# Graph-mixed nucleus attention, layer norms and two graph convolutions

A Trainium2 kernel in raw Bass, and a series of changes to it. Each change is traced through the code, then its result is given.

The kernel works on 26 row tiles of 128 nodes: two attention steps, each with an adjacency product per tile, followed by three more passes over the adjacency for the normalised graph convolutions. The sync engine streams half-row chunks of the adjacency into `a32`, moves rows out and back, and issues the DMA transposes. The scalar and vector engines split fp32 operands into high and low fp16 parts, and the tensor engine multiplies those parts into PSUM accumulators. The vector engine takes logits, finds the nucleus threshold, normalises and evacuates PSUM, while the gpsimd engine builds constants and column sums. Semaphores counted per row or chunk order the engines among each other, and `v.drain()` orders dependent vector operations.

## The inputs

The reference program's inputs, by name, type and shape:

~~~text
x: float32 [3327, 256]
adj: float32 [3327, 3327]
L0_gnn_W1: float32 [256, 64]
L0_gnn_W2: float32 [64, 64]
L0_gnn_W3: float32 [256, 64]
L0_gnn_U1: float32 [2, 256, 256]
L0_gnn_U2: float32 [2, 256, 256]
L0_gnn_U3: float32 [2, 256, 256]
L0_gnn_gamma: float32 [256]
L0_gnn_beta: float32 [256]
L2_gnn_W: float32 [256]
L3_gnn_weight: float32 [256, 256]
L3_gnn_bias: float32 [256]
~~~

## The kernel

This version passes the check below. Parts that the changes do not touch are left out, as marked.

~~~python
from contextlib import ExitStack
import concourse.bass as bass
from concourse import mybir
F32, F16, I32 = mybir.dt.float32, mybir.dt.float16, mybir.dt.int32
ALU = mybir.AluOpType
ACT = mybir.ActivationFunctionType
AX = mybir.AxisListType
P = 128
N = 3327
T = (N + P - 1) // P
NP = T * P
D = 256
DK = 64
HALF = T // 2
CH = HALF * P
LC = 512
NLC = (NP + LC - 1) // LC
STEPS = 2
LN_EPS = 1e-5
P_NUC = 0.9
SCALE_A = 256.0
SCALE_P = 4096.0
SCALE_U = 64.0
T_LOW, T_HIGH = 2.5e-5, 1.1
BISECT = (7, 10)
SEG = 13
SEGW = NP // SEG
SORTED = 32
EXACT = 44
def graph_kernel(nc, x, adj_t, adj_n, W1, W2, W3, U1, U2, U3, gamma, beta, wl2, wl3, bias, out):
    ctx = ExitStack()
    with ctx:
        def sb(name, shape, dt=F32):
            return ctx.enter_context(nc.sbuf_tensor(name, shape, dt))
        def sem(name):
            return ctx.enter_context(nc.semaphore(name))
        def dram(name, shape, dt):
            return nc.dram_tensor(name, shape, dt, kind="Internal").ap()
# ... lines 39 to 101 left out
            "negmax Z c mid F g hi base s8 t Ft part unres q1 Zk rz lo g2 negt gl cnt deg inv".split())}
        eps = sb("eps", [P, 1])
        def psum(name, cols=LC):
            return ctx.enter_context(nc.psum_tensor(name, [P, cols], F32))
        lg = [psum(f"lg{i}") for i in range(3)]
        accs = [psum("acc0"), psum("acc1")]
        acc_p = psum("acc_p")
        acc_z = psum("acc_z")
        acc_x = psum("acc_x")
        sp_steps = sem("sp_steps")
        x_in, w_in, u_in = sem("x_in"), sem("w_in"), sem("u_in")
        consts_made = sem("consts_made")
        wq_hi, wq_split, u_hi, u_lo = sem("wq_hi"), sem("wq_split"), sem("u_hi"), sem("u_lo")
        var_ready, std_ready = sem("var_ready"), sem("std_ready")
        relu_ready, m0_hi, m0_lo = sem("relu_ready"), sem("m0_hi"), sem("m0_lo")
        h_out = sem("h_out")
        xt_in, m0_in = sem("xt_in"), sem("m0_in")
        prj_ready, prj_taken = sem("prj_ready"), sem("prj_taken")
        logit_ready, logit_taken = sem("logit_ready"), sem("logit_taken")
        negmax_ready, exp_done = sem("negmax_ready"), sem("exp_done")
        kept_ready, ph_done, pl_done = sem("kept_ready"), sem("ph_done"), sem("pl_done")
        pth_in, ptl_in = sem("pth_in"), sem("ptl_in")
        attn_ready, attn_taken = sem("attn_ready"), sem("attn_taken")
        a_in = [sem("a_in0"), sem("a_in1")]
        hi_done, lo_done, col_done = sem("hi_done"), sem("lo_done"), sem("col_done")
        chunk_used = sem("chunk_used")
        s_taken = sem("s_taken")
        fb_made = sem("fb_made")
        xa_out = sem("xa_out")
        h_in, y_made, y_out = sem("h_in"), sem("y_made"), sem("y_out")
        ut_in, z_ready = sem("ut_in"), sem("z_ready")
        cnt_taken, root_ready = sem("cnt_taken"), sem("root_ready")
        op_made, op_t = sem("op_made"), sem("op_t")
        g_ready, g_made = sem("g_ready"), sem("g_made")
        row_made, row_out = sem("row_made"), sem("row_out")
        def wait(eng, s, v):
            if not (isinstance(v, int) and v <= 0):
                eng.wait_ge(s, v)
        def dma_wait(sp, s, v):
            wait(sp, s, v)
            if not isinstance(v, int):
                sp.sem_inc(sp_steps, 1)
        def chunk(pass_no, i, b):
            return 2 * T * pass_no + 2 * i + b
        def rows(d, i):
            return d[bass.ts(i, P), :]
        def tiles(d):
            return d.rearrange("(t p) c -> p t c", p=P)
        wst = e[:, 0:5 * P]
        ust = pt[:, :, :, :].rearrange("p s t c -> p (s t c)").bitcast(F32)[:, 0:12 * D]
        block = ctx.enter_context(nc.Block())
        @block.sync
        def _(sp):
            def load_a(pass_no, i, b):
                g = chunk(pass_no, i, b)
                src = adj_n if pass_no == 4 else adj_t
                dma_wait(sp, hi_done, g - 1)
                dma_wait(sp, lo_done, g - 1)
                if pass_no == 0:
                    dma_wait(sp, col_done, g - 1)
                elif pass_no == 1 and isinstance(i, int) and i == 0:
                    dma_wait(sp, col_done, 2 * T)
                sp.dma_start(a32[:, b, :], src[i, :, b, :]).then_inc(a_in[b], 16)
            sp.dma_start(xr, tiles(x)).then_inc(x_in, 16)
            w5 = wst.rearrange("p (a c) -> p a c", a=5)
            for dup in range(2):
                half = slice(dup * DK, (dup + 1) * DK)
                sp.dma_start(w5[:, 0:2, half], W1.rearrange("(d p) c -> p d c", p=P)).then_inc(w_in, 16)
                sp.dma_start(w5[:, 2:4, half], W3.rearrange("(d p) c -> p d c", p=P)).then_inc(w_in, 16)
                sp.dma_start(w5[0:DK, 4, half], W2).then_inc(w_in, 16)
                sp.dma_start(w5[DK:P, 4, half], W2).then_inc(w_in, 16)
            for dst, src in ((gam, gamma), (bet, beta), (w2r, wl2), (bia, bias)):
                sp.dma_start(dst[:, :], src.partition_broadcast(P)).then_inc(w_in, 16)
            sp.dma_start(w3_s[:, :, :], wl3.rearrange("(d p) c -> p d c", p=P)).then_inc(w_in, 16)
            for s in range(STEPS):
                for n, U in enumerate((U1, U2, U3)):
                    first = (3 * s + n) * 2 * D
                    sp.dma_start(ust[:, first:first + 2 * D].rearrange("p (d c) -> p d c", d=2),
                                 U[s].rearrange("(d p) c -> p d c", p=P)).then_inc(u_in, 16)
            for b in range(2):
                load_a(0, 0, b)
            dma_wait(sp, m0_lo, 1)
            sp.dma_start(tiles(d_h), xr).then_inc(h_out, 16)
            sp.dma_start(tiles(dx_h), m0h[:, :, 0:D]).then_inc(h_out, 16)
            sp.dma_start(tiles(dx_l), m0l[:, :, :]).then_inc(h_out, 16)
            dma_wait(sp, h_out, 48)
            dma_wait(sp, wq_split, 1)
            def transposed_operand():
                sp.dma_start_transpose(xt_h, dx_h).then_inc(xt_in, 16)
                sp.dma_start_transpose(xt_l[:, :, :], dx_l).then_inc(xt_in, 16)
            def transposed_weights(s, i):
                dma_wait(sp, ph_done, s * T + i + 1)
                dma_wait(sp, attn_ready, s * T + i)
                if s == 0 and isinstance(i, int) and i == 0:
                    dma_wait(sp, u_lo, 1)
                sp.dma_start_transpose(pt[:, 0, :, :], pb[:, 0, :]).then_inc(pth_in, 16)
                dma_wait(sp, pl_done, s * T + i + 1)
                sp.dma_start_transpose(pt[:, 1, :, :], pb[:, 1, :]).then_inc(ptl_in, 16)
            def attention_rows_out(i):
                dma_wait(sp, attn_taken, i + 1)
                sp.dma_start(rows(dx_h, i), r2h[:, 2 * D:3 * D]).then_inc(xa_out, 16)
                sp.dma_start(rows(dx_l, i), r2l[:, 2 * D:3 * D]).then_inc(xa_out, 16)
            def next_chunks(s, i):
                last = isinstance(i, int) and i == T - 1
                for b in range(2):
                    load_a(s + 1 if last else s, 0 if last else i + 1, b)
            transposed_operand()
            def step0(i):
                next_chunks(0, i)
                if not (isinstance(i, int) and i == 0):
                    attention_rows_out(i - 1)
                transposed_weights(0, i)
            step0(0)
            with sp.Fori(1, T - 1) as i:
                step0(i)
            step0(T - 1)
            attention_rows_out(T - 1)
            dma_wait(sp, xa_out, 32 * T)
            dma_wait(sp, chunk_used, 2 * T)
            sp.dma_start(m0h[:, :, 0:D], tiles(dx_h)).then_inc(m0_in, 16)
            sp.dma_start(m0l[:, :, :], tiles(dx_l)).then_inc(m0_in, 16)
            transposed_operand()
            def hidden_in(i):
                dma_wait(sp, y_made, i)
                sp.dma_start(stage[:, 0, 0:D], rows(d_h, i)).then_inc(h_in, 16)
            def operands_now(i):
                dma_wait(sp, attn_taken, T + i + 1)
                dma_wait(sp, s_taken, T + i + 1)
                sp.dma_start_transpose(ut_h[:, 6:12, :], r2h[:, :]).then_inc(ut_in, 16)
                sp.dma_start_transpose(ut_l[:, 6:12, :], r2l[:, :]).then_inc(ut_in, 16)
            def operands_before(i):
                dma_wait(sp, z_ready, i)
                sp.dma_start_transpose(ut_h[:, 0:4, :], fbh[:, i, :]).then_inc(ut_in, 16)
                sp.dma_start_transpose(ut_l[:, 0:4, :], fbl[:, i, :]).then_inc(ut_in, 16)
                sp.dma_start_transpose(ut_h[:, 4:6, :], m0h[:, i, 0:D]).then_inc(ut_in, 16)
                sp.dma_start_transpose(ut_l[:, 4:6, :], m0l[:, i, :]).then_inc(ut_in, 16)
            def y_rows_out(i):
                dma_wait(sp, y_made, i + 1)
                sp.dma_start(rows(d_y, i), stage[:, 1, 0:D]).then_inc(y_out, 16)
            def step1(i):
                next_chunks(1, i)
                if isinstance(i, int) and i == 0:
                    dma_wait(sp, fb_made, 1)
                    dma_wait(sp, m0_in, 32)
                    operands_before(i)
                    transposed_weights(1, i)
                    return
                hidden_in(i - 1)
                operands_now(i - 1)
                operands_before(i)
                transposed_weights(1, i)
                y_rows_out(i - 1)
            step1(0)
            with sp.Fori(1, T - 1) as i:
                step1(i)
            step1(T - 1)
            hidden_in(T - 1)
            operands_now(T - 1)
            y_rows_out(T - 1)
            dma_wait(sp, y_out, 16 * T)
            sp.dma_start(xr, tiles(x)).then_inc(x_in, 16)
            sp.dma_start(yr, tiles(d_y)).then_inc(x_in, 16)
            def hidden_transposed(i):
                dma_wait(sp, op_made, T + i + 1)
                dma_wait(sp, g_ready, i)
                sp.dma_start_transpose(ut_h[:, 0:2, :], r2h[:, 0:D]).then_inc(op_t, 16)
                sp.dma_start_transpose(ut_l[:, 0:2, :], r2l[:, 0:D]).then_inc(op_t, 16)
            def result_out(i):
                dma_wait(sp, row_made, i + 1)
                sp.dma_start(rows(out, i), xr[:, i, :]).then_inc(row_out, 16)
            for pass_no in (2, 3, 4):
                def layer(i, pass_no=pass_no):
                    if not (pass_no == 4 and isinstance(i, int) and i == T - 1):
                        next_chunks(pass_no, i)
                    if not (isinstance(i, int) and i == 0):
                        if pass_no == 3:
                            hidden_transposed(i - 1)
                        if pass_no == 4:
                            result_out(i - 1)
                layer(0)
                with sp.Fori(1, T - 1) as i:
                    layer(i)
                layer(T - 1)
                if pass_no == 3:
                    hidden_transposed(T - 1)
            result_out(T - 1)
            dma_wait(sp, row_out, 16 * T)
        @block.gpsimd
        def _(pool):
            pool.memset(ident[:, :], 0.0)
            pool.memset(m0h[:, :, D:D + 2], 1.0)
            pool.memset(ones[:, :], 1.0)
            pool.memset(flag[:, :], 0.0)
            pool.memset(pen[:, :], 0.0)
            pool.memset(eps[:, :], LN_EPS)
            pool.drain()
            pool.affine_select(out=ident[:, :], in_=ident[:, :], compare_op=ALU.not_equal, fill=SCALE_A,
                               base=0, pattern=[[-1, P]], channel_multiplier=1).then_inc(consts_made, 1)
            pool.wait_ge(h_out, 48)
            pool.memset(csum, 0.0)
            pool.drain()
            with pool.Fori(0, T) as i:
                for b in range(2):
                    half = slice(b * HALF, (b + 1) * HALF)
                    pool.wait_ge(a_in[b], 16 * (i + 1))
                    pool.tensor_tensor(csum[:, half, :], csum[:, half, :],
                                       a32[:, b, :].rearrange("p (t c) -> p t c", t=HALF),
                                       ALU.add).then_inc(col_done, 1)
        @block.scalar
        def _(act):
            def split_hi(pass_no, i, b):
                act.wait_ge(a_in[b], 16 * (T * pass_no + i + 1))
                wait(act, chunk_used, chunk(pass_no, i, b) - 1)
                act.activation(a_h[:, b, :], a32[:, b, :], ACT.Copy, scale=SCALE_A).then_inc(hi_done, 1)
            def roots(n):
                act.wait_ge(var_ready, n)
                act.activation(rstd[:, :], mean[:, :, 1], ACT.Sqrt, bias=eps[:, 0:1]).then_inc(std_ready, 1)
            def operand_hi(n, src):
                act.wait_ge(relu_ready, n)
                act.activation(m0h[:, :, 0:D], src, ACT.Copy).then_inc(m0_hi, 1)
            act.wait_ge(w_in, 16 * 13)
            act.activation(wq_h[:, :, :].rearrange("p a c -> p (a c)"), wst, ACT.Copy, scale=SCALE_U)
            act.activation(w3_h[:, :, :], w3_s[:, :, :], ACT.Copy, scale=SCALE_U).then_inc(wq_hi, 1)
            act.wait_ge(consts_made, 1)
            roots(1)
            operand_hi(1, xr)
            act.wait_ge(u_in, 16 * 6)
            act.activation(u_h[:, :, :].rearrange("p a c -> p (a c)"), ust, ACT.Copy, scale=SCALE_U).then_inc(u_hi, 1)
            for s in range(STEPS):
                def scores(i, s=s):
                    for b in range(2):
                        split_hi(s, i, b)
                    act.wait_ge(negmax_ready, s * T + i + 1)
                    act.activation(e[:, 0:N], e[:, 0:N], ACT.Exp, bias=col["negmax"],
                                   accum_out=col["Z"]).then_inc(exp_done, 1)
                    act.wait_ge(kept_ready, s * T + i + 1)
                    act.activation(pb[:, 0, :], e[:, :], ACT.Copy, scale=SCALE_P).then_inc(ph_done, 1)
                scores(0)
                with act.Fori(1, T) as i:
                    scores(i)
            roots(2)
            roots(3)
            operand_hi(2, yr)
            act.wait_ge(var_ready, 4)
            act.activation(dis[:, :], rcs[:, :], ACT.Sqrt).then_inc(std_ready, 1)
            for pass_no in (2, 3, 4):
                def root(i, pass_no=pass_no):
                    if pass_no == 2:
                        act.wait_ge(cnt_taken, i + 1)
                        act.activation(col["cnt"], stage[:, 1, D:D + 1], ACT.Sqrt).then_inc(root_ready, 1)
                    if pass_no < 4:
                        act.wait_ge(var_ready, 4 + T * (pass_no - 2) + i + 1)
                        act.activation(rstd[:, 0:1], mean[:, 0, 1:2], ACT.Sqrt, bias=eps[:, 0:1]).then_inc(std_ready, 1)
                for b in range(2):
                    split_hi(pass_no, 0, b)
                with act.Fori(1, T) as i:
                    for b in range(2):
                        split_hi(pass_no, i, b)
                    root(i - 1)
                root(T - 1)
        @block.vector
        def _(v):
            def ts(*a, **k):
                return v.tensor_scalar(*a, **k)
            def split_lo(pass_no, i, b):
                g = chunk(pass_no, i, b)
                v.wait_ge(hi_done, g + 1)
                v.scalar_tensor_tensor(a_l[:, b, :], a32[:, b, :], SCALE_A, a_h[:, b, :],
                                       ALU.mult, ALU.subtract).then_inc(lo_done, 1)
            def statistics(t, src):
                v.bn_stats(bst[:, 0:6], src)
                v.drain()
                v.bn_aggr(bst[:, 6:8], bst[:, 0:6])
                v.drain()
                v.tensor_copy(mean[:, t, :], bst[:, 6:8])
            def batched_stats(src, n):
                with v.Fori(0, T) as t:
                    statistics(t, src[:, t, :])
                v.drain().then_inc(var_ready, 1)
                v.wait_ge(std_ready, n)
                v.reciprocal(rstd[:, :], rstd[:, :])
                v.drain()
            def apply(dst, src):
                with v.Fori(0, T) as t:
                    ts(dst[:, t, :], src[:, t, :], mean[:, t, 0:1], rstd[:, bass.ds(t, 1)], ALU.subtract, ALU.mult)
                v.drain()
            v.wait_ge(wq_hi, 1)
            v.scalar_tensor_tensor(w3_l[:, :, :], w3_s[:, :, :], SCALE_U, w3_h[:, :, :], ALU.mult, ALU.subtract)
            v.scalar_tensor_tensor(wq_l[:, :, :].rearrange("p a c -> p (a c)"), wst, SCALE_U,
                                   wq_h[:, :, :].rearrange("p a c -> p (a c)"), ALU.mult, ALU.subtract).then_inc(wq_split, 1)
            v.wait_ge(x_in, 16)
            batched_stats(xr, 1)
# ... lines 394 to 398 left out
            v.scalar_tensor_tensor(u_l[:, :, :].rearrange("p a c -> p (a c)"), ust, SCALE_U,
                                   u_h[:, :, :].rearrange("p a c -> p (a c)"), ALU.mult, ALU.subtract).then_inc(u_lo, 1)
            v.wait_ge(h_out, 48)
            def projections(s):
                qh, ql = dump[0:DK, 0:LC], dump[0:DK, LC:2 * LC]
                for c in range(NLC):
                    w = min(LC, NP - c * LC)
                    cols = slice(c * LC, c * LC + w)
                    n = 3 * (NLC * s + c)
                    v.wait_ge(prj_ready, n + 1)
                    ts(k_h[:, cols], acc_x[:, 0:w], 1 / SCALE_U, None, ALU.mult)
                    v.drain()
                    v.scalar_tensor_tensor(k_l[:, cols], acc_x[:, 0:w], 1 / SCALE_U, k_h[:, cols],
                                           ALU.mult, ALU.subtract).then_inc(prj_taken, 1)
                    v.wait_ge(prj_ready, n + 2)
                    ts(qh[:, 0:w], acc_z[0:DK, 0:w], 1 / SCALE_U, None, ALU.mult)
                    v.drain()
                    v.scalar_tensor_tensor(ql[:, 0:w], acc_z[0:DK, 0:w], 1 / SCALE_U, qh[:, 0:w],
                                           ALU.mult, ALU.subtract).then_inc(prj_taken, 1)
                    v.wait_ge(prj_ready, n + 3)
                    ts(q_s[:, cols], acc_p[:, 0:w], 1 / SCALE_U, None, ALU.mult)
                    v.drain()
                    v.scalar_tensor_tensor(q_s[DK:P, cols], acc_p[DK:P, 0:w], 1 / SCALE_U, q_s[DK:P, cols],
                                           ALU.mult, ALU.subtract).then_inc(prj_taken, 1)
            def take_logits(s, i):
                v.drain()
                for c in range(NLC):
                    w = min(LC, N - c * LC)
                    v.wait_ge(logit_ready, NLC * (s * T + i) + c + 1)
                    ts(e[:, c * LC:c * LC + w], lg[c % 3][:, 0:w], 1.0, None, ALU.mult, ALU.max,
                       accum_out=cmx[:, c:c + 1]).then_inc(logit_taken, 1)
                v.drain()
                v.reduce_max(col["negmax"], cmx[:, 0:NLC], AX.X)
                v.drain()
                ts(col["negmax"], col["negmax"], -1.0, None, ALU.mult).then_inc(negmax_ready, 1)
            def mass_above(t, name="F"):
                v.scalar_tensor_tensor(dump[:, 0:N], e[:, 0:N], t, e[:, 0:N], ALU.is_gt, ALU.mult,
                                       accum_out=col[name])
                v.drain()
            def find_threshold(s, i):
# ... lines 439 to 442 left out
                for k in range(BISECT[s]):
# ... lines 444 to 451 left out
                    v.drain()
                wait(v, pth_in, 16 * (s * T + i))
                wait(v, ptl_in, 16 * (s * T + i))
                v.scalar_tensor_tensor(win[:, 0:NP], e[:, :], col["mid"], e[:, :], ALU.is_le, ALU.mult,
                                       accum_out=col["gl"])
# ... lines 457 to 538 left out
            def weights_lo(s, i):
                v.wait_ge(ph_done, s * T + i + 1)
                v.scalar_tensor_tensor(pb[:, 1, :], e[:, :], SCALE_P, pb[:, 0, :],
                                       ALU.mult, ALU.subtract).then_inc(pl_done, 1)
            def take_s(s, i):
                v.drain()
                v.wait_ge(chunk_used, chunk(s, i, 1) + 1)
                acc = accs[0]
                if s == 0:
                    one = bass.ds(i, 1)
                    ts(col["deg"], acc[:, D:D + 1], SCALE_A * 1e-12, None, ALU.max)
                    v.drain()
                    v.reciprocal(rrs[:, one], col["deg"])
                    v.drain()
                    ts(fbh[:, i, 0:D], acc[:, 0:D], rrs[:, one], None, ALU.mult)
                    v.drain()
                    v.scalar_tensor_tensor(fbl[:, i, 0:D], acc[:, 0:D], rrs[:, one], fbh[:, i, 0:D],
                                           ALU.mult, ALU.subtract).then_inc(s_taken, 1)
                else:
                    one = bass.ds(i, 1)
                    wait(v, ut_in, 96 * i)
                    ts(r2h[:, 0:D], acc[:, 0:D], rrs[:, one], None, ALU.mult)
                    ts(r2h[:, D:2 * D], acc[:, D:2 * D], rcs[:, one], None, ALU.mult)
                    v.drain()
                    v.scalar_tensor_tensor(r2l[:, 0:D], acc[:, 0:D], rrs[:, one], r2h[:, 0:D],
                                           ALU.mult, ALU.subtract)
                    v.scalar_tensor_tensor(r2l[:, D:2 * D], acc[:, D:2 * D], rcs[:, one], r2h[:, D:2 * D],
                                           ALU.mult, ALU.subtract).then_inc(s_taken, 1)
            def norm_factor():
                v.drain()
                ts(col["rz"], col["Zk"], SCALE_P, None, ALU.mult)
                v.drain()
                v.reciprocal(col["rz"], col["rz"])
                v.drain()
            def take_attention(s, i):
                v.wait_ge(attn_ready, s * T + i + 1)
                if s == 0:
                    wait(v, xa_out, 32 * i)
                ts(r2h[:, 2 * D:3 * D], acc_p[:, 0:D], col["rz"], None, ALU.mult)
                v.drain()
                v.scalar_tensor_tensor(r2l[:, 2 * D:3 * D], acc_p[:, 0:D], col["rz"], r2h[:, 2 * D:3 * D],
                                       ALU.mult, ALU.subtract).then_inc(attn_taken, 1)
                v.drain()
            def take_z(i):
                v.drain()
                v.wait_ge(z_ready, i + 1)
                v.wait_ge(h_in, 16 * (i + 1))
                wait(v, y_out, 16 * i)
                v.scalar_tensor_tensor(stage[:, 1, 0:D], acc_z[:, 0:D], 1 / SCALE_U, stage[:, 0, 0:D],
                                       ALU.mult, ALU.add).then_inc(y_made, 1)
            for s in range(STEPS):
                if s == 1:
# ... lines 591 to 602 left out
                    v.drain()
                    with v.Fori(0, T) as i:
                        one = bass.ds(i, 1)
                        v.tensor_tensor(stage[:, 0, 0:D], fbh[:, i, 0:D], fbl[:, i, 0:D], ALU.add)
                        v.drain()
                        ts(fbh[:, i, D:2 * D], stage[:, 0, 0:D], rstd[:, one], None, ALU.mult)
                        v.drain()
                        v.scalar_tensor_tensor(fbl[:, i, D:2 * D], stage[:, 0, 0:D], rstd[:, one],
                                               fbh[:, i, D:2 * D], ALU.mult, ALU.subtract)
                        v.drain()
                    v.drain().then_inc(fb_made, 1)
                projections(s)
                v.wait_ge(prj_ready, 3 * NLC * (s + 1))
                v.memset(e[:, N:NP], 0.0)
                def head(i, s=s):
                    take_logits(s, i)
                    for b in range(2):
                        split_lo(s, i, b)
                    v.drain()
                    v.wait_ge(exp_done, s * T + i + 1)
                def tail(i, s=s):
                    weights_lo(s, i)
                    take_s(s, i)
                head(0)
                find_threshold(s, 0)
                tail(0)
                norm_factor()
                with v.Fori(1, T) as i:
                    head(i)
                    take_attention(s, i - 1)
                    find_threshold(s, i)
                    weights_lo(s, i)
                    if s == 1:
                        take_z(i - 1)
                    take_s(s, i)
                    norm_factor()
                take_attention(s, T - 1)
                if s == 1:
                    take_z(T - 1)
            v.wait_ge(x_in, 48)
            batched_stats(yr, 2)
            apply(yr, yr)
            v.tensor_tensor(yr, yr, gam[:, None, :].broadcast_to([P, T, D]), ALU.mult)
            v.drain()
            v.tensor_tensor(yr, yr, bet[:, None, :].broadcast_to([P, T, D]), ALU.add)
            v.drain()
# ... lines 649 to 658 left out
            for pass_no in (2, 3, 4):
                def chunk_lo(i, b, pass_no=pass_no):
                    if pass_no == 2:
                        v.wait_ge(hi_done, chunk(pass_no, i, b) + 1)
                        ts(mask[:, b, :], a32[:, b, :], 0.0, None, ALU.is_gt)
                    split_lo(pass_no, i, b)
                def take(i, pass_no=pass_no):
                    v.drain()
                    v.wait_ge(chunk_used, chunk(pass_no, i, 1) + 1)
                    if pass_no == 2:
                        v.tensor_copy(stage[:, 1, 0:D + 1], accs[1][:, 0:D + 1])
                        v.tensor_copy(stage[:, 0, 0:D + 1], accs[0][:, 0:D + 1]).then_inc(s_taken, 1)
                        v.drain().then_inc(cnt_taken, 1)
                    elif pass_no == 3:
                        v.scalar_tensor_tensor(xr[:, i, :], accs[0][:, 0:D], 1 / SCALE_A, xr[:, i, :],
                                               ALU.mult, ALU.add).then_inc(s_taken, 1)
                    else:
                        ts(stage[:, 0, 0:D], accs[0][:, 0:D], dis[:, bass.ds(i, 1)], 1 / SCALE_A, ALU.mult,
                           ALU.mult).then_inc(s_taken, 1)
                    v.drain()
                def finish(i, pass_no=pass_no):
                    v.drain()
                    if pass_no == 4:
                        v.tensor_tensor(xr[:, i, :], xr[:, i, :], bia[:, :], ALU.add)
                        v.drain()
                        v.tensor_tensor(xr[:, i, :], xr[:, i, :], stage[:, 0, 0:D], ALU.add).then_inc(row_made, 1)
                        return
                    if pass_no == 2:
# ... lines 687 to 710 left out
                    if pass_no == 2:
# ... lines 712 to 716 left out
                        v.tensor_tensor(m1[:, 1, i, :], stage[:, 1, 0:D], m1[:, 0, i, :],
                                        ALU.subtract).then_inc(op_made, 1)
                    else:
                        wait(v, op_t, 32 * i)
                        ts(r2h[:, 0:D], stage[:, 1, 0:D], 0.0, None, ALU.max)
                        v.drain()
                        v.scalar_tensor_tensor(r2l[:, 0:D], stage[:, 1, 0:D], 0.0, r2h[:, 0:D],
                                               ALU.max, ALU.subtract).then_inc(op_made, 1)
                def weighted(i):
                    v.drain()
                    v.wait_ge(g_ready, i + 1)
                    ts(stage[:, 1, 0:D], acc_x[:, 0:D], dis[:, bass.ds(i, 1)], 1 / SCALE_U, ALU.mult, ALU.mult)
                    v.drain()
                    v.tensor_copy(m0h[:, i, 0:D], stage[:, 1, 0:D])
                    v.drain()
                    v.tensor_tensor(m0l[:, i, :], stage[:, 1, 0:D], m0h[:, i, 0:D], ALU.subtract)
                    v.drain().then_inc(g_made, 1)
                def layer(i, pass_no=pass_no):
                    chunk_lo(i, 0)
                    take(i - 1)
                    chunk_lo(i, 1)
                    if pass_no == 3 and not (isinstance(i, int) and i < 2):
                        weighted(i - 2)
                    finish(i - 1)
# ... lines 741 to 752 left out
        def _(pe):
            mm = pe.matmul
            def three(out, wh, wl, mh, ml, start, stop):
                mm(out, wh, mh, start=start, stop=False)
                mm(out, wh, ml, start=False, stop=False)
                return mm(out, wl, mh, start=False, stop=stop)
            def projections(s):
                pe.wait_ge(xt_in, 32 * (s + 1))
                pe.wait_ge(wq_split, 1)
                for c in range(NLC):
                    w = min(LC, NP - c * LC)
                    cols = slice(c * LC, c * LC + w)
                    n = 3 * (NLC * s + c)
                    wait(pe, prj_taken, n)
                    for d in range(2):
                        last = three(acc_x[:, 0:w], wq_h[:, 2 + d, :], wq_l[:, 2 + d, :], xt_h[:, d, cols],
                                     xt_l[:, d, cols], d == 0, d == 1)
                    last.then_inc(prj_ready, 1)
                    for d in range(2):
                        last = three(acc_z[0:DK, 0:w], wq_h[:, d, 0:DK], wq_l[:, d, 0:DK], xt_h[:, d, cols],
                                     xt_l[:, d, cols], d == 0, d == 1)
                    last.then_inc(prj_ready, 1)
                    pe.wait_ge(prj_taken, n + 2)
                    three(acc_p[:, 0:w], wq_h[0:DK, 4, :], wq_l[0:DK, 4, :], dump[0:DK, 0:w],
                          dump[0:DK, LC:LC + w], True, True).then_inc(prj_ready, 1)
            def logits(s, i):
                for c in range(NLC):
                    w = min(LC, N - c * LC)
                    n = NLC * (s * T + i) + c
                    if c < 3:
                        wait(pe, logit_taken, NLC * (s * T + i))
                    else:
                        pe.wait_ge(logit_taken, n - 2)
                    mm(lg[c % 3][:, 0:w], q_s[:, bass.ts(i, P)], k_h[:, c * LC:c * LC + w], start=True, stop=False)
                    mm(lg[c % 3][:, 0:w], q_s[:, bass.ts(i, P)], k_l[:, c * LC:c * LC + w], start=False,
                       stop=True).then_inc(logit_ready, 1)
            def attention(s, i):
                pe.wait_ge(pth_in, 16 * (s * T + i + 1))
                pe.wait_ge(ptl_in, 16 * (s * T + i + 1))
                wait(pe, attn_taken, s * T + i)
                for kt in range(T):
                    last = three(acc_p[:, 0:D], pt[:, 0, kt, :], pt[:, 1, kt, :], m0h[:, kt, 0:D], m0l[:, kt, :],
                                 kt == 0, kt == T - 1)
                last.then_inc(attn_ready, 1)
            def adjacency(pass_no, i):
                wait(pe, s_taken, T * pass_no + i)
                acc = accs[0]
                if pass_no == 0:
                    mm(acc[:, 0:D + 1], ident[:, :], m0h[:, i, 0:D + 1], start=True, stop=False)
                    mm(acc[:, 0:D], ident[:, :], m0l[:, i, :], start=False, stop=False)
                if pass_no == 1:
                    mm(acc[:, :], ident[:, :], fbh[:, i, :], start=True, stop=False)
                    mm(acc[:, :], ident[:, :], fbl[:, i, :], start=False, stop=False)
                for b in range(2):
                    g = chunk(pass_no, i, b)
                    pe.wait_ge(hi_done, g + 1)
                    pe.wait_ge(lo_done, g + 1)
                    for k in range(HALF):
                        kt = b * HALF + k
                        wh, wl = a_h[:, b, k * P:(k + 1) * P], a_l[:, b, k * P:(k + 1) * P]
                        width = (D + 1, 2 * D, D + 1, D, D)[pass_no]
                        mh, ml = {
                            0: (m0h[:, kt, 0:D + 1], m0l[:, kt, :]),
                            1: (fbh[:, kt, :], fbl[:, kt, :]),
                            2: (m0h[:, kt, 0:D + 1], m0l[:, kt, :]),
                            3: (m1[:, 0, kt, :], m1[:, 1, kt, :]),
                            4: (m0h[:, kt, 0:D], m0l[:, kt, :]),
                        }[pass_no]
                        narrow = width if pass_no == 1 else D
                        final = kt == T - 1
                        mm(acc[:, 0:width], wh, mh, start=(pass_no > 1 and kt == 0), stop=False)
                        mm(acc[:, 0:narrow], wh, ml, start=False, stop=False)
                        last = mm(acc[:, 0:width], wl, mh, start=False, stop=final)
                        if pass_no == 2:
                            wm = mask[:, b, k * P:(k + 1) * P]
                            mm(accs[1][:, 0:width], wm, mh, start=(kt == 0), stop=False)
                            last = mm(accs[1][:, 0:D], wm, ml, start=False, stop=final)
                    last.then_inc(chunk_used, 1)
            def u_products(i):
                pe.wait_ge(ut_in, 96 * (i + 1))
                wait(pe, y_made, i)
                for d in range(12):
                    last = three(acc_z[:, 0:D], ut_h[:, d, :], ut_l[:, d, :], u_h[:, d, :], u_l[:, d, :],
                                 d == 0, d == 11)
                last.then_inc(z_ready, 1)
            pe.wait_ge(consts_made, 1)
            for s in range(STEPS):
                projections(s)
                pe.wait_ge(prj_taken, 3 * NLC * (s + 1))
                if s == 0:
                    pe.wait_ge(m0_lo, 1)
                    pe.wait_ge(u_lo, 1)
                else:
                    pe.wait_ge(fb_made, 1)
                    pe.wait_ge(m0_in, 32)
                logits(s, 0)
                adjacency(s, 0)
                with pe.Fori(1, T) as i:
                    logits(s, i)
                    attention(s, i - 1)
                    adjacency(s, i)
                    if s == 1:
                        u_products(i - 1)
                attention(s, T - 1)
                if s == 1:
                    u_products(T - 1)
            def weight_product(i):
                pe.wait_ge(op_t, 32 * (i + 1))
                wait(pe, g_made, i)
                for d in range(2):
                    last = three(acc_x[:, 0:D], ut_h[:, d, :], ut_l[:, d, :], w3_h[:, d, :], w3_l[:, d, :],
                                 d == 0, d == 1)
                last.then_inc(g_ready, 1)
            for pass_no in (2, 3, 4):
                if pass_no == 2:
                    pe.wait_ge(m0_lo, 2)
                if pass_no == 3:
                    pe.wait_ge(op_made, T)
                if pass_no == 4:
                    pe.wait_ge(g_made, T)
                adjacency(pass_no, 0)
                if pass_no == 3:
                    adjacency(pass_no, 1)
                with pe.Fori(2 if pass_no == 3 else 1, T) as i:
                    if pass_no == 3:
                        weight_product(i - 2)
                    adjacency(pass_no, i)
                if pass_no == 3:
                    weight_product(T - 2)
                    weight_product(T - 1)
_INS = ["x", "adj_t", "adj_n", "W1", "W2", "W3", "U1", "U2", "U3", "gamma", "beta", "wl2", "wl3", "bias"]
def kernel(**inputs):
    import numpy as np
    import concourse.bacc as bacc
    from concourse.bass_utils import run_bass_kernel_spmd
    adj, x = np.asarray(inputs["adj"]), np.asarray(inputs["x"])
# ... lines 889 to 904 left out
    args = [nc.dram_tensor(n, arrays[n].shape, F32, kind="ExternalInput").ap() for n in _INS]
    out = nc.dram_tensor("out", (NP, D), F32, kind="ExternalOutput").ap()
# ... lines 907 to 910 left out
~~~

## The check

Each version is built for the chip and then run in the instruction-level simulator with its race detector on. The run must end, and the outputs must be finite and agree with the reference within bounds. A version can fail by a data race (a PSUM bank conflict among them), a semaphore race, a deadlock, NaN or inf, wrong values, a read of memory that it has not written, or a refusal by the build. The simulator fills memory that was never written with NaN and refuses most reads of bytes that still belong to an earlier tile.

## Change 1, to the kernel above

~~~diff
--- before.py
+++ after.py
@@ -267,7 +267,7 @@
                 sp.dma_start_transpose(ut_h[:, 0:2, :], r2h[:, 0:D]).then_inc(op_t, 16)
                 sp.dma_start_transpose(ut_l[:, 0:2, :], r2l[:, 0:D]).then_inc(op_t, 16)
             def result_out(i):
-                dma_wait(sp, row_made, i + 1)
+                sp.wait_ge(row_made, i + 1)
                 sp.dma_start(rows(out, i), xr[:, i, :]).then_inc(row_out, 16)
             for pass_no in (2, 3, 4):
                 def layer(i, pass_no=pass_no):
@@ -285,7 +285,7 @@
                 if pass_no == 3:
                     hidden_transposed(T - 1)
             result_out(T - 1)
-            dma_wait(sp, row_out, 16 * T)
+            sp.wait_ge(row_out, 16 * T)
         @block.gpsimd
         def _(pool):
             pool.memset(ident[:, :], 0.0)
@@ -371,9 +371,8 @@
             def statistics(t, src):
                 v.bn_stats(bst[:, 0:6], src)
                 v.drain()
-                v.bn_aggr(bst[:, 6:8], bst[:, 0:6])
-                v.drain()
-                v.tensor_copy(mean[:, t, :], bst[:, 6:8])
+                v.bn_aggr(mean[:, t, :], bst[:, 0:6])
+                v.drain()
             def batched_stats(src, n):
                 with v.Fori(0, T) as t:
                     statistics(t, src[:, t, :])
@@ -421,7 +420,6 @@
                     v.scalar_tensor_tensor(q_s[DK:P, cols], acc_p[DK:P, 0:w], 1 / SCALE_U, q_s[DK:P, cols],
                                            ALU.mult, ALU.subtract).then_inc(prj_taken, 1)
             def take_logits(s, i):
-                v.drain()
                 for c in range(NLC):
                     w = min(LC, N - c * LC)
                     v.wait_ge(logit_ready, NLC * (s * T + i) + c + 1)
~~~

The change uses plain `sp.wait_ge` in `result_out` and after it, lets `bn_aggr` write `mean` directly, and drops the `v.drain()` that opens `take_logits`. Two things are to be checked: whether every earlier vector access to `e` and `cmx` is finished before `take_logits` writes them, and whether the loop's wait on `row_made` holds back the store of `xr` without an increment of `sp_steps`.

`take_logits` is reached through `head`. In the loop, `head(i)` follows a `norm_factor()` whose last line is `v.drain()`, so every vector access of the previous row to `e` and `cmx` lies before that drain. `head(0)` follows `v.memset(e[:, N:NP], 0.0)`, which writes column 3327, while the seven logit chunks write columns 0 to 3326 (6 × 512 + 255). Older accesses lie before the drains in `projections(s)`. Nothing that overlaps is outstanding. In `statistics`, the drain after `bn_aggr` stands before the next `bn_stats` rewrites `bst`.

In pass 4, `finish(i)` puts the `row_made` increment on the add that completes `xr[:, i, :]`, so count `i + 1` means row `i` is written. The Trainium skill ("DMA: Bandwidth & Descriptors") states that a semaphore wait happens on the issuing sequencer before dispatch, and `sp.wait_ge(row_made, i + 1)` stands there, directly before the store. The old increment came after that wait and held nothing back. `row_out` reaches 26 × 16 = 416, the count awaited at the end.

Verdict: it passes the check.

Result: the version passed the check.

## Change 2, to the kernel above

~~~diff
--- before.py
+++ after.py
@@ -108,7 +108,6 @@
         acc_p = psum("acc_p")
         acc_z = psum("acc_z")
         acc_x = psum("acc_x")
-        sp_steps = sem("sp_steps")
         x_in, w_in, u_in = sem("x_in"), sem("w_in"), sem("u_in")
         consts_made = sem("consts_made")
         wq_hi, wq_split, u_hi, u_lo = sem("wq_hi"), sem("wq_split"), sem("u_hi"), sem("u_lo")
@@ -140,7 +139,7 @@
         def dma_wait(sp, s, v):
             wait(sp, s, v)
             if not isinstance(v, int):
-                sp.sem_inc(sp_steps, 1)
+                sp.wait_ge(w_in, 16)
         def chunk(pass_no, i, b):
             return 2 * T * pass_no + 2 * i + b
         def rows(d, i):
@@ -212,7 +211,8 @@
                     attention_rows_out(i - 1)
                 transposed_weights(0, i)
             step0(0)
-            with sp.Fori(1, T - 1) as i:
+            step0(1)
+            with sp.Fori(2, T - 1) as i:
                 step0(i)
             step0(T - 1)
             attention_rows_out(T - 1)
@@ -252,7 +252,8 @@
                 transposed_weights(1, i)
                 y_rows_out(i - 1)
             step1(0)
-            with sp.Fori(1, T - 1) as i:
+            step1(1)
+            with sp.Fori(2, T - 1) as i:
                 step1(i)
             step1(T - 1)
             hidden_in(T - 1)
@@ -279,7 +280,8 @@
                         if pass_no == 4:
                             result_out(i - 1)
                 layer(0)
-                with sp.Fori(1, T - 1) as i:
+                layer(1)
+                with sp.Fori(2, T - 1) as i:
                     layer(i)
                 layer(T - 1)
                 if pass_no == 3:
@@ -627,7 +629,7 @@
                 find_threshold(s, 0)
                 tail(0)
                 norm_factor()
-                with v.Fori(1, T) as i:
+                def tile(i, s=s):
                     head(i)
                     take_attention(s, i - 1)
                     find_threshold(s, i)
@@ -636,6 +638,9 @@
                         take_z(i - 1)
                     take_s(s, i)
                     norm_factor()
+                tile(1)
+                with v.Fori(2, T) as i:
+                    tile(i)
                 take_attention(s, T - 1)
                 if s == 1:
                     take_z(T - 1)
@@ -847,12 +852,15 @@
                     pe.wait_ge(m0_in, 32)
                 logits(s, 0)
                 adjacency(s, 0)
-                with pe.Fori(1, T) as i:
+                def tile(i, s=s):
                     logits(s, i)
                     attention(s, i - 1)
                     adjacency(s, i)
                     if s == 1:
                         u_products(i - 1)
+                tile(1)
+                with pe.Fori(2, T) as i:
+                    tile(i)
                 attention(s, T - 1)
                 if s == 1:
                     u_products(T - 1)
@@ -873,7 +881,9 @@
                 adjacency(pass_no, 0)
                 if pass_no == 3:
                     adjacency(pass_no, 1)
-                with pe.Fori(2 if pass_no == 3 else 1, T) as i:
+                    weight_product(0)
+                    adjacency(pass_no, 2)
+                with pe.Fori(3 if pass_no == 3 else 1, T) as i:
                     if pass_no == 3:
                         weight_product(i - 2)
                     adjacency(pass_no, i)
~~~

The change removes `sp_steps`, makes `dma_wait` follow each register-valued wait with a wait on `w_in`, and peels one iteration from several sync, vector and tensor loops. Two things are to be checked: whether the wait on `w_in` can stand in for the `sp_steps` increment before each DMA, and whether the peeled calls and shortened loops run every index once in the old order, `weight_product` included.

`dma_wait` still executes the register-valued wait first on the sync queue, and that wait alone keeps the following DMA from being dispatched. The old increment came behind it and blocked nothing. The new line waits for 16 on `w_in`, which 8 + 4 + 1 = 13 weight loads raise by 16 each to 208. All 13 are issued before the first sync loop and wait for no loop, so the added wait is satisfied by loads already under way and cannot close a circle.

The sync calls run indices 0, 1, then 2 to 24, then 25, in each of the five passes. The vector and tensor loops of a step run 0, `tile(1)`, then 2 to 25, with the same body order. In `step1(1)` the integer count 0 for `y_made` is skipped, where the loop's wait for 0 passed at once.

In pass 3 the tensor engine runs `adjacency` 0 and 1, `weight_product(0)`, `adjacency` 2. From `i = 3` the loop pairs `weight_product` 1 to 23 with `adjacency` 3 to 25, and 24 and 25 follow. Every index occurs once, in the old order.

Verdict: it passes the check.

Result: the version passed the check.

## Change 3, to the kernel above

~~~diff
--- before.py
+++ after.py
@@ -609,7 +609,6 @@
                         v.drain()
                         v.scalar_tensor_tensor(fbl[:, i, D:2 * D], stage[:, 0, 0:D], rstd[:, one],
                                                fbh[:, i, D:2 * D], ALU.mult, ALU.subtract)
-                        v.drain()
                     v.drain().then_inc(fb_made, 1)
                 projections(s)
                 v.wait_ge(prj_ready, 3 * NLC * (s + 1))
@@ -627,7 +626,7 @@
                 find_threshold(s, 0)
                 tail(0)
                 norm_factor()
-                with v.Fori(1, T) as i:
+                def tile(i, s=s):
                     head(i)
                     take_attention(s, i - 1)
                     find_threshold(s, i)
@@ -636,6 +635,9 @@
                         take_z(i - 1)
                     take_s(s, i)
                     norm_factor()
+                tile(1)
+                with v.Fori(2, T) as i:
+                    tile(i)
                 take_attention(s, T - 1)
                 if s == 1:
                     take_z(T - 1)
~~~

The change removes the `v.drain()` that ends the loop body filling `fbh` and `fbl`, and peels iteration 1 of the vector engine's main loop into `tile(1)`. Two things are to be checked: whether the last read of `stage[:, 0, 0:D]` is finished before the next iteration's `tensor_tensor` overwrites it, and whether `tile(1)` and `Fori(2, T)` keep every semaphore count the old loop had.

Each trip of the filling loop writes `stage[:, 0, 0:D]` with a `v.tensor_tensor`, drains, reads it in the `ts` that fills `fbh[:, i, D:2 * D]`, drains, and reads it again in the `v.scalar_tensor_tensor` that fills `fbl[:, i, D:2 * D]`. The body now ends there. The next trip opens by overwriting the same 256 columns, and `v.drain().then_inc(fb_made, 1)` comes only after all 26 trips.

At the start of trip 1 the latest drain is the one before trip 0's second read. It covers the `ts` but not the `scalar_tensor_tensor`, so the write to `stage` is unordered against that read. The Trainium skill ("VectorE: DVE Perf Modes") draws the last input consumed before the following operation issues, but adds that a next operation that is not held starts earlier, so that drawing is no substitute for the drain, and the race detector's rule is broken.

`tile(1)` and the 24 trips of `Fori(2, T)` give indices 1 to 25, each with 7 `logit_taken`, 2 `lo_done` and one `attn_taken`, so the counts hold. Step 0 completes, and step 1 then meets the race on `stage`.

Verdict: it fails with a data race.

Result: the version failed with a data race.

~~~text
RaceCondition: Single-core race (core 0)
WRITE(stage) without proper synchronization with prior op READ(stage) which is DVE instruction #2667, but this WRITE is only synchronized with DVE instructions through #2666.
Prior Instruction I-1709 : DVE TensorScalarPtr out=[dt.float16@wide_set:R[DVE_tmp_1707][[26624, 128], [1, 256]]] in=[dt.float32@stage_set:[[516, 128], [1, 256]], dt.float32@rstd_set:R[DVE_tmp_1700][[26, 128], [1, 1]], dt.float16@wide_set:R[DVE_tmp_1695][[26624, 128], [1, 256]]] op0=AluOpType.mult reverse0=False op1=AluOpType.subtract reverse1=False apply_transpose=False is_tensor_scalar_addr=False is_scalar_tensor_tensor=True is_tensor_tensor_scan=False negate_second_output=False 
[cut]
~~~
